# Keeping all expert weights resident in SBUF and moving the attention set-up from the Vector engine to the Pool engine

A Trainium2 kernel in raw Bass, reviewed for correctness before it was run.

## The reference

~~~python
import numpy as np
import jax
import jax.numpy as jnp
def _softmax(x, axis=-1):
    return jax.nn.softmax(x, axis=axis)
def _gelu(x):
    return jax.nn.gelu(x, approximate=True)
def _silu(x):
    return jax.nn.silu(x)
def _sigmoid(x):
    return jax.nn.sigmoid(x)
def _layernorm(x, axis=-1, eps=1e-05):
    m = jnp.mean(x, axis=axis, keepdims=True)
    v = jnp.var(x, axis=axis, keepdims=True)
    return (x - m) / jnp.sqrt(v + eps)
def _scatter_add(tgt, idx, src, axis=0):
    return tgt.at[idx].add(src)
def _segment_sum(src, seg, n):
    return jax.ops.segment_sum(src, seg, n)
kernel_name = 'mk_macaron_d1_jaxref_r8_874bb7'
def setup_inputs(seed: int=0):
    np.random.seed(seed)
    _w = jnp.asarray
    def _L0_attn_setup():
        import jax, jax.numpy as jnp
        import numpy as np
        B, T, C, NF = (8, 256, 128, 64)
        EPS = 1e-06
        def mmnorm(x):
            return x / (jnp.max(jnp.abs(x), axis=-1, keepdims=True) + EPS)
        def _scanner(y, x, freq_W, freq_b, out_W, out_b):
            z = jnp.concatenate([y, x], axis=-1)
            f = z @ freq_W + freq_b
            z = jnp.concatenate([jnp.sin(f), jnp.cos(f)], -1) @ out_W + out_b
            return mmnorm(z)
        key = jax.random.key(seed)
        ks = jax.random.split(key, 8)
        def w(k, shape, fan_in):
            return jax.random.normal(k, shape, jnp.float32) * (1.0 / np.sqrt(fan_in))
        return {'x': jax.random.normal(ks[0], (B, T, C), jnp.float32), 'attn_W': w(ks[1], (C, 2 * C), C), 'attn_b': jnp.zeros((2 * C,), jnp.float32), 'freq_W': w(ks[2], (2 * C, NF), 2 * C), 'freq_b': jnp.zeros((NF,), jnp.float32), 'out_W': w(ks[3], (2 * NF, C), 2 * NF), 'out_b': jnp.zeros((C,), jnp.float32), 'proj_W': w(ks[4], (C, C), C), 'proj_b': jnp.zeros((C,), jnp.float32), 'identity': jax.random.uniform(ks[5], (C,), jnp.float32)}
    _L0_attn_in = _L0_attn_setup()
    def _L0_ffn_setup():
        import jax, jax.numpy as jnp
        import numpy as np
        B, S, H, FF, E = (4, 512, 128, 512, 8)
        EPS = 1e-05
        key = jax.random.key(seed)
        ks = jax.random.split(key, 8)
        std = 0.02
        return {'x': jax.random.normal(ks[0], (B, S, H), jnp.float32), 'norm_weight': jnp.ones((H,), jnp.float32), 'router_w': jax.random.normal(ks[1], (E, H), jnp.float32) * std, 'router_b': jnp.zeros((E,), jnp.float32), 'fc1_w': jax.random.normal(ks[2], (E, FF, H), jnp.float32) * std, 'fc1_b': jnp.zeros((E, FF), jnp.float32), 'fc2_w': jax.random.normal(ks[3], (E, H, FF), jnp.float32) * std, 'fc2_b': jnp.zeros((E, H), jnp.float32)}
    _L0_ffn_in = _L0_ffn_setup()
    _d = {'L0_attn_x': _L0_attn_in['x'], 'L0_attn_attn_W': _L0_attn_in['attn_W'], 'L0_attn_attn_b': _L0_attn_in['attn_b'], 'L0_attn_freq_W': _L0_attn_in['freq_W'], 'L0_attn_freq_b': _L0_attn_in['freq_b'], 'L0_attn_out_W': _L0_attn_in['out_W'], 'L0_attn_out_b': _L0_attn_in['out_b'], 'L0_attn_proj_W': _L0_attn_in['proj_W'], 'L0_attn_proj_b': _L0_attn_in['proj_b'], 'L0_attn_identity': _L0_attn_in['identity'], 'L0_ffn_norm_weight': _L0_ffn_in['norm_weight'], 'L0_ffn_router_w': _L0_ffn_in['router_w'], 'L0_ffn_router_b': _L0_ffn_in['router_b'], 'L0_ffn_fc1_w': _L0_ffn_in['fc1_w'], 'L0_ffn_fc1_b': _L0_ffn_in['fc1_b'], 'L0_ffn_fc2_w': _L0_ffn_in['fc2_w'], 'L0_ffn_fc2_b': _L0_ffn_in['fc2_b']}
    _x0 = _d['L0_attn_x']
    _d['L0_attn_x'] = jax.random.normal(jax.random.fold_in(jax.random.key(seed), 1), (4, 512, 128), dtype=_x0.dtype)
    del _x0
    return _d
def reference(L0_attn_x, L0_attn_attn_W, L0_attn_attn_b, L0_attn_freq_W, L0_attn_freq_b, L0_attn_out_W, L0_attn_out_b, L0_attn_proj_W, L0_attn_proj_b, L0_attn_identity, L0_ffn_norm_weight, L0_ffn_router_w, L0_ffn_router_b, L0_ffn_fc1_w, L0_ffn_fc1_b, L0_ffn_fc2_w, L0_ffn_fc2_b):
    def _L0_attn_ref(x, attn_W, attn_b, freq_W, freq_b, out_W, out_b, proj_W, proj_b, identity):
        import jax, jax.numpy as jnp
        import numpy as np
        B, T, C, NF = (8, 256, 128, 64)
        EPS = 1e-06
        def mmnorm(x):
            return x / (jnp.max(jnp.abs(x), axis=-1, keepdims=True) + EPS)
        def _scanner(y, x, freq_W, freq_b, out_W, out_b):
            z = jnp.concatenate([y, x], axis=-1)
            f = z @ freq_W + freq_b
            z = jnp.concatenate([jnp.sin(f), jnp.cos(f)], -1) @ out_W + out_b
            return mmnorm(z)
        b, t, c = x.shape
        qv = x @ attn_W + attn_b
        q, v = (qv[..., :c], qv[..., c:])
        n = 1
        while n < t:
            prev = jnp.concatenate([jnp.broadcast_to(identity, (b, n, c)), q[:, :t - n]], axis=1)
            q = _scanner(prev, q, freq_W, freq_b, out_W, out_b)
            n *= 2
        Y = q * v
        return Y @ proj_W + proj_b
    def _L0_ffn_ref(x, norm_weight, router_w, router_b, fc1_w, fc1_b, fc2_w, fc2_b):
        import jax, jax.numpy as jnp
        import numpy as np
        B, S, H, FF, E = (4, 512, 128, 512, 8)
        EPS = 1e-05
        b, s, h = x.shape
        T = b * s
        e = router_w.shape[0]
        cap = T // e
        x_flat = x.reshape(T, h)
        xn = x_flat * jax.lax.rsqrt(jnp.mean(x_flat * x_flat, axis=-1, keepdims=True) + EPS) * norm_weight
        logits = xn @ router_w.T + router_b
        probs = jax.nn.softmax(logits, axis=-1)
        gates, idx = jax.lax.top_k(probs.T, cap)
        xe = xn[idx]
        hmid = jnp.einsum('ech,efh->ecf', xe, fc1_w) + fc1_b[:, None, :]
        hmid = jax.nn.gelu(hmid, approximate=False)
        ye = jnp.einsum('ecf,ehf->ech', hmid, fc2_w) + fc2_b[:, None, :]
        flat_idx = idx.reshape(-1)
        weighted = (ye * gates[..., None]).reshape(-1, h)
        out = jnp.zeros((T, h), x.dtype).at[flat_idx].add(weighted)
        gate_sums = jnp.zeros((T, 1), x.dtype).at[flat_idx].add(gates.reshape(-1, 1))
        out = out / jnp.maximum(gate_sums, 1e-09)
        return out.reshape(b, s, h)
    x = L0_attn_x
    x = x + 0.5 * _L0_ffn_ref(_layernorm(x, axis=-1), L0_ffn_norm_weight, L0_ffn_router_w, L0_ffn_router_b, L0_ffn_fc1_w, L0_ffn_fc1_b, L0_ffn_fc2_w, L0_ffn_fc2_b)
    x = x + _L0_attn_ref(_layernorm(x, axis=-1), L0_attn_attn_W, L0_attn_attn_b, L0_attn_freq_W, L0_attn_freq_b, L0_attn_out_W, L0_attn_out_b, L0_attn_proj_W, L0_attn_proj_b, L0_attn_identity)
    x = x + 0.5 * _L0_ffn_ref(_layernorm(x, axis=-1), L0_ffn_norm_weight, L0_ffn_router_w, L0_ffn_router_b, L0_ffn_fc1_w, L0_ffn_fc1_b, L0_ffn_fc2_w, L0_ffn_fc2_b)
    return x
_drawn_inputs = setup_inputs
def setup_inputs(seed=0):
    import zlib
    import numpy as np
    out = dict(_drawn_inputs(seed))
    spreads = {'L0_attn_attn_b': (0.0, 0.1),
     'L0_attn_freq_b': (0.0, 0.1),
     'L0_attn_out_b': (0.0, 0.1),
     'L0_attn_proj_b': (0.0, 0.1),
     'L0_ffn_norm_weight': (1.0, 0.2),
     'L0_ffn_router_b': (0.0, 0.763),
     'L0_ffn_fc1_b': (0.0, 0.441),
     'L0_ffn_fc2_b': (0.0, 0.1)}
    factors = {}
    for name, (base, spread) in spreads.items():
        noise = np.random.default_rng([zlib.crc32(name.encode()), seed]).standard_normal(out[name].shape)
        drawn = base * np.exp(spread * noise) if base else spread * noise
        out[name] = jnp.asarray(drawn.astype(out[name].dtype))
    for name, factor in factors.items():
        out[name] = (out[name] * factor).astype(out[name].dtype)
    return out
~~~

## The kernel before

This version passed the check below.

Parts that the change does not touch are left out, as marked.

~~~python
from contextlib import ExitStack
import numpy as np
import concourse.bass as bass
from concourse import mybir
BATCHES, SEQ, C = 4, 512, 128
P = 128
TOKENS = BATCHES * SEQ
TILES = TOKENS // P
TPB = SEQ // P
EXPERTS, FF = 8, 512
CAP = TOKENS // EXPERTS
FT = FF // P
CT = CAP // P
NF = 64
STEPS = (SEQ - 1).bit_length()
PAD = SEQ // 2
ROW = C + EXPERTS
BLOB = FF + FT * C + FT
LN_EPS, RMS_EPS, MM_EPS, GATE_EPS = 1e-5, 1e-5, 1e-6, 1e-9
PER_TURN = float(1.0 / (2.0 * np.pi))
ROUND = 1.5 * 2.0**23
TWO_PI = 6.283185
DIGITS = 8
SHIFTS = [26, 22, 18, 14, 10, 6, 2, 0]
SEGS = P // EXPERTS
ALU = mybir.AluOpType
ACT = mybir.ActivationFunctionType
# ... lines 28 to 31 left out
X = mybir.AxisListType.X
CF = {}
# ... lines 34 to 36 left out
CF_WIDTH = sum(w for _, w in CF.values())
# ... lines 38 to 59 left out
class Chain:
    def __init__(self, eng, sem):
        self.eng, self.sem, self.n, self.base = eng, sem, 0, 0
    def mark(self, ins):
        ins.then_inc(self.sem, 1)
        self.n += 1
    def wait(self):
        self.eng.wait_ge(self.sem, self.base + self.n)
    def link(self, ins):
        self.mark(ins)
        self.wait()
def build(nc, x, attn_w, attn_b, freq_w, freq_b, out_w, out_b, proj_w, proj_b, identity,
          norm_w, router_wt, router_b, blob, fc2_b, const_f, const_i, out):
    ctx = ExitStack()
    with ctx:
        def sb(name, shape, dt=F32):
            return ctx.enter_context(nc.sbuf_tensor(name, shape, dt))
        def sem(name):
            return ctx.enter_context(nc.semaphore(name))
        rows_dram = [nc.dram_tensor(f"rows{k}", [TOKENS, ROW], F32, kind="Internal").ap() for k in range(2)]
        acc_dram = [nc.dram_tensor(f"acc{k}", [TOKENS, C], F32, kind="Internal").ap() for k in range(2)]
        cf = sb("cf", [P, CF_WIDTH])
        ci = sb("ci", [P, 2 * DIGITS], I32)
        def const(name):
            o, w = CF[name]
            return cf[:, o:o + w]
        ident = const("ident")
        xres = sb("xres", [P, TILES, C])
        normed = sb("normed", [P, TILES, ROW])
        stats = sb("stats", [P, TILES, 6])
        mv = sb("mv", [P, TILES, 2])
        newton = sb("newton", [P, 3, TILES])
        newton_b = sb("newton_b", [P, TILES])
        shift_by = sb("shift_by", [P, TILES])
        norm_col = sb("norm_col", [P, 1])
# ... lines 95 to 123 left out
        gates_t = sb("gates_t", [P, P])
        same_bf = sb("same_bf", [P, P], BF16)
        before = sb("before", [P, EXPERTS * CT, P], BF16)
        token_in = sb("token_in", [P, EXPERTS * CT])
        token_f = sb("token_f", [P, EXPERTS * CT])
        token_i = sb("token_i", [P, EXPERTS * CT], I32)
        gate_sum = sb("gate_sum", [P, TILES])
        gate_cap = sb("gate_cap", [P, TILES])
        gate_rec = sb("gate_rec", [P, TILES])
        weights = sb("weights", [P, 2, BLOB])
        fc2_bias = sb("fc2_bias", [P, 2, C])
        taken = sb("taken", [P, EXPERTS, CT, ROW])
        taken_t = sb("taken_t", [P, 2, CAP])
        hidden = sb("hidden", [P, 2, FT, CAP])
        y_sum = sb("y_sum", [P, 2, CT, C])
        y_gated = sb("y_gated", [P, 4, CT, C])
        acc_sb = sb("acc_sb", [P, TILES, C])
        zeros = sb("zeros", [P, TPB * C])
        attn_w_sb = sb("attn_w_sb", [P, 2 * C])
        attn_b_sb = sb("attn_b_sb", [P, 2])
        freq_in = sb("freq_in", [P, 2, NF])
        freq_sb = sb("freq_sb", [P, 2, 2, NF])
        out_w_sb = sb("out_w_sb", [P, C])
        proj_w_sb = sb("proj_w_sb", [P, C])
        ident_col = sb("ident_col", [P, 1])
        rows3 = sb("rows3", [3, 3, C])
        rest3 = sb("rest3", [3, 2, 3 * C])
        parts3 = sb("parts3", [3, 3, 3 * C], BF16)
        pick3 = sb("pick3", [3, 2, 3 * C])
        bias3 = sb("bias3", [3, 3, C], BF16)
        ones3 = sb("ones3", [3, SEQ], BF16)
        q = sb("q", [P, BATCHES, PAD + SEQ])
        v = sb("v", [P, BATCHES, SEQ])
        turns = sb("turns", [P, 2, SEQ])
        frac = sb("frac", [P, 2, SEQ])
        waves = sb("waves", [P, 2, SEQ])
        q_tok = sb("q_tok", [P, 2, TPB, C])
        z_max = sb("z_max", [P, 2, TPB])
        z_rec = sb("z_rec", [P, 2, TPB])
        gated = sb("gated", [P, 2, SEQ])
        quad = ctx.enter_context(nc.psum_tensor("quad", [P, 4, SEQ], F32))
        bank = [ctx.enter_context(nc.psum_tensor(f"bank{i}", [P, SEQ], F32)) for i in range(4)]
        s_const = sem("s_const")
        s_x = [sem(f"s_x{b}") for b in range(BATCHES)]
        s_wts = sem("s_wts")
        s_zeros = sem("s_zeros")
        s_setup = sem("s_setup")
        s_attn_setup = sem("s_attn_setup")
        s_out = sem("s_out")
        s_dve = sem("s_dve")
        ffn = []
        for k in range(2):
            f = {}
            for n in ("normed", "normed_act", "shift", "norm_ps", "norm_t", "logit", "centred", "exp", "prob",
                      "prob_et", "prob_ps", "prob_t", "wide", "cand_ps", "enough", "digit_ps", "cnt", "cnt_ps",
                      "pcnt", "pcnt_ps", "owner", "rank_ps", "token_act", "token", "gates", "gsum_ps", "rows",
                      "take_ps", "take_t", "hid_ps", "hid", "y_ps", "y", "acc", "res",
                      "weights0", "weights1", *(f"taken{e}" for e in range(EXPERTS)),
                      *(f"back{b}" for b in range(BATCHES))):
                f[n] = sem(f"s{k}_{n}")
            ffn.append(f)
        a_shift = sem("a_shift")
        a_normed = sem("a_normed")
        a_normed_act = sem("a_normed_act")
        a_norm_ps = sem("a_norm_ps")
        a_norm_t = sem("a_norm_t")
        a_qv_ps = sem("a_qv_ps")
# ... lines 191 to 207 left out
        def _(sp):
            for b in range(BATCHES):
                tiles = slice(b * TPB, (b + 1) * TPB)
                sp.dma_start(xres[:, tiles, :], x_tiles[:, tiles, :]).then_inc(s_x[b], 16)
            sp.dma_start(cf[:, :], const_f).then_inc(s_const, 16)
            sp.dma_start(ci[:, :], const_i).then_inc(s_const, 16)
            sp.dma_start(norm_col[:, :], norm_w.rearrange("(p a) -> p a", a=1)).then_inc(s_const, 16)
            sp.dma_start(router_sb[:, :], router_wt).then_inc(s_const, 16)
            sp.dma_start(router_bias[:, :], router_b.rearrange("(a e) -> a e", a=1).to_broadcast([P, EXPERTS]))\
              .then_inc(s_const, 16)
            sp.dma_start(attn_w_sb[:, :], attn_w).then_inc(s_wts, 16)
            sp.dma_start(attn_b_sb[:, :], attn_b).then_inc(s_wts, 16)
            sp.dma_start(freq_in[:, :, :], freq_w.rearrange("(h p) n -> p h n", p=P)).then_inc(s_wts, 16)
            sp.dma_start(out_w_sb[:, :], out_w).then_inc(s_wts, 16)
            sp.dma_start(proj_w_sb[:, :], proj_w).then_inc(s_wts, 16)
            sp.dma_start(ident_col[:, :], identity.rearrange("(p a) -> p a", a=1)).then_inc(s_wts, 16)
            for half in range(2):
                sp.dma_start(rows3[:, 0, half * NF:(half + 1) * NF],
                             freq_b.rearrange("(a n) -> a n", a=1).to_broadcast([3, NF])).then_inc(s_wts, 16)
            for n, b in enumerate((out_b, proj_b)):
                sp.dma_start(rows3[:, 1 + n, :], b.rearrange("(a n) -> a n", a=1).to_broadcast([3, C]))\
                  .then_inc(s_wts, 16)
            def load_expert(f, e, par):
                sp.dma_start(weights[:, par, :], blob_e[bass.ds(e, 1), :, :].rearrange("a p n -> (a p) n"))\
                  .then_inc(f[f"weights{par}"], 16)
                sp.dma_start(fc2_bias[:, par, :], fc2_b[bass.ds(e, 1), :].to_broadcast([P, C]))\
                  .then_inc(f[f"weights{par}"], 16)
            for k in range(2):
                f = ffn[k]
                if k:
                    sp.wait_ge(ffn[0]["y"], EXPERTS)
                for par in range(2):
                    load_expert(f, par, par)
                sp.wait_ge(f["prob"], 1)
                sp.dma_start(rows_dram[k].rearrange("(t p) n -> p t n", p=P), normed[:, :, :]).then_inc(f["rows"], 16)
                for e in range(2, EXPERTS):
                    sp.wait_ge(f["y"], e - 1)
                    load_expert(f, e, e % 2)
                sp.wait_ge(f["acc"], 16 * BATCHES + 32 * EXPERTS)
                for b in range(BATCHES):
                    tiles = slice(b * TPB, (b + 1) * TPB)
                    sp.dma_start(acc_sb[:, tiles, :], acc_dram[k].rearrange("(t p) c -> p t c", p=P)[:, tiles, :])\
                      .then_inc(f[f"back{b}"], 16)
            for b in range(BATCHES):
                tiles = slice(b * TPB, (b + 1) * TPB)
                sp.wait_ge(ffn[1]["res"], b + 1)
                sp.dma_start(out_tiles[:, tiles, :], xres[:, tiles, :]).then_inc(s_out, 16)
            sp.wait_ge(s_out, 16 * BATCHES)
        @block.gpsimd
        def _(pool):
            nc.gpsimd.memset(zeros[:, :], 0.0).then_inc(s_zeros, 1)
            nc.gpsimd.memset(ones3[:, :], 1.0).then_inc(s_setup, 1)
            pool.wait_ge(s_wts, 16 * 10)
            nc.gpsimd.tensor_copy(q[:, :, 0:PAD], ident_col[:, :].rearrange("p (a b) -> p a b", a=1)
                                  .to_broadcast([P, BATCHES, PAD])).then_inc(s_attn_setup, 1)
            pool.wait_ge(s_zeros, 1)
            for k in range(2):
                for b in range(BATCHES):
                    pool.dma_start(acc_dram[k].rearrange("(p t) c -> p (t c)", p=P)[:, b * TPB * C:(b + 1) * TPB * C],
                                   zeros[:, :]).then_inc(ffn[k]["acc"], 16)
            def gather(f, k, e):
                pool.wait_ge(f["token"], e // 2 + 1)
                for c in range(CT):
                    n = e * CT + c
                    nc.gpsimd.indirect_dma_start(
                        out=taken[:, e, c, :], out_offset=None, in_=rows_dram[k],
                        in_offset=bass.IndirectOffsetOnAxis(ap=token_i[:, n:n + 1], axis=0))\
                      .then_inc(f[f"taken{e}"], 16)
            def scatter(f, k, e):
                pool.wait_ge(f["acc"], 16 * BATCHES + 32 * e)
                pool.wait_ge(f["y"], e + 1)
                for c in range(CT):
                    n = e * CT + c
                    nc.gpsimd.indirect_dma_start(
                        out=acc_dram[k], out_offset=bass.IndirectOffsetOnAxis(ap=token_i[:, n:n + 1], axis=0),
                        in_=y_gated[:, e % 4, c, :], in_offset=None, compute_op=ALU.add).then_inc(f["acc"], 16)
            for k in range(2):
                f = ffn[k]
                pool.wait_ge(f["rows"], 16)
                ahead = 4
                for e in range(ahead):
# ... lines 289 to 294 left out
        def _(act):
# ... lines 296 to 300 left out
            def ffn_act(k):
# ... lines 302 to 306 left out
                if k == 0:
                    act.wait_ge(s_const, 16 * 5)
                for b in range(BATCHES):
                    act.wait_ge(f["norm_ps"], b + 1)
# ... lines 311 to 319 left out
                for b in range(BATCHES):
                    tiles = slice(b * TPB, (b + 1) * TPB)
                    nc.scalar.activation(
                        prob_wide[:, tiles, :, :],
                        normed[:, tiles, C:ROW].rearrange("p t (e a) -> p t e a", a=1)
                        .to_broadcast([P, TPB, EXPERTS, SEGS]), ACT.Copy).then_inc(f["wide"], 1)
                act.wait_ge(f["prob_ps"], 1)
                nc.scalar.activation(prob_t[:, :], bank[0][:, 0:P], ACT.Copy).then_inc(f["prob_t"], 1)
                act.wait_ge(f["rank_ps"], 4)
                for m in range(2 * CT):
                    n = TILES - 2 * CT + m
                    nc.scalar.activation(before[:, n, 0:P - 1], quad[:, 3, m * P:(m + 1) * P - 1], ACT.Sign,
                                         bias=const("half")[:, m % CT:m % CT + 1], scale=-1.0,
                                         accum_out=token_in[:, n:n + 1])
                nc.scalar.activation(token_f[:, TILES - 2 * CT:TILES],
                                     quad[:, 3, :].rearrange("p (m t) -> p m t", t=P)[:, :, P - 1], ACT.Copy)\
                    .then_inc(f["token_act"], 1)
                for e in range(EXPERTS):
                    for half in range(2):
                        act.wait_ge(f["hid_ps"], 2 * e + half + 1)
                        for t in range(2):
                            ft = 2 * half + t
                            ins = nc.scalar.activation(
                                hidden[:, e % 2, ft, :], quad[:, 2 * (e % 2) + half, t * CAP:(t + 1) * CAP], ACT.Gelu,
                                bias=weights[:, e % 2, FF + FT * C + ft:FF + FT * C + ft + 1])
                        ins.then_inc(f["hid"], 1)
            ffn_act(0)
            nc.scalar.preload_act_table(ACT.Sin)
            act.wait_ge(a_shift, 1)
            normalise_odd(0, a_normed_act)
            normalise_odd(1, a_normed_act)
            for b in range(BATCHES):
                act.wait_ge(a_norm_ps, b + 1)
                if b >= 2:
# ... lines 354 to 360 left out
                nc.scalar.activation(v[:, b, :], bank[3][:, :], ACT.Identity,
                                     bias=attn_b_sb[:, 1:2]).then_inc(a_qv, 1)
            def copy_q(b, u):
                act.wait_ge(a_qt, u + 1)
                nc.scalar.activation(q[:, b, PAD:PAD + SEQ], bank[b % 2][:, :], ACT.Copy).then_inc(a_q, 1)
            def sines(b, u):
                act.wait_ge(a_frac, u + 1)
                nc.scalar.activation(waves[:, b % 2, :], frac[:, b % 2, :], ACT.Sin, scale=-TWO_PI)\
                  .then_inc(a_waves, 1)
            def whole_turns(b, u):
                act.wait_ge(a_f, u + 1)
                nc.scalar.activation(turns[:, b % 2, :], quad[:, b % 2, :], ACT.Copy, bias=ROUND).then_inc(a_turns, 1)
            for u in range(BATCHES):
                if u >= 3:
# ... lines 375 to 391 left out
        def _(dve):
            chain = Chain(dve, s_dve)
            link = chain.link
            def token_stats(b):
                for g in range(b * TPB, (b + 1) * TPB):
                    chain.mark(nc.vector.bn_stats(stats[:, g, :], xres[:, g, :]))
                chain.wait()
                for g in range(b * TPB, (b + 1) * TPB):
                    chain.mark(nc.vector.bn_aggr(mv[:, g, :], stats[:, g, :]))
            def inverse_root(mul, add, ready):
                val, y, y2 = newton[:, 0, :], newton[:, 1, :], newton[:, 2, :]
                link(nc.vector.tensor_scalar(val, mv[:, :, 1], mul, add, ALU.mult, ALU.add))
# ... lines 404 to 419 left out
            def ffn_dve(k):
                f = ffn[k]
                chain.wait()
                inverse_root(1.0 + RMS_EPS, LN_EPS * RMS_EPS, f["shift"])
                normalise_even(f["normed"])
                dve.wait_ge(f["logit"], BATCHES)
                link(nc.vector.tensor_tensor(
                    logits[:, :, :], bank[2][:, 0:P].rearrange("p (t e) -> p t e", e=EXPERTS),
                    router_bias[:, :].rearrange("p (a e) -> p a e", a=1).to_broadcast([P, TILES, EXPERTS]), ALU.add))
                link(nc.vector.tensor_reduce(tok_max[:, :], logits[:, :, :], X, ALU.max))
                nc.vector.tensor_tensor(logits[:, :, :], logits[:, :, :], over_tiles(tok_max[:, :]),
                                        ALU.subtract).then_inc(f["centred"], 1)
                dve.wait_ge(f["exp"], 1)
                link(nc.vector.tensor_reduce(tok_sum[:, :], expd[:, :, :], X, ALU.add))
                link(nc.vector.reciprocal(tok_rec[:, :], tok_sum[:, :]))
                nc.vector.tensor_tensor(normed[:, :, C:ROW], expd[:, :, :], over_tiles(tok_rec[:, :]),
                                        ALU.mult).then_inc(f["prob"], 1)
                nc.vector.tensor_tensor(
                    prob_et[:, :, :], expd[:, :, :].rearrange("p t e -> p e t"),
                    tok_rec[:, :].rearrange("p (a t) -> p a t", a=1).to_broadcast([P, EXPERTS, TILES]),
                    ALU.mult).then_inc(f["prob_et"], 1)
                link(nc.vector.memset(prefix[:, :], 0))
                dve.wait_ge(f["cand_ps"], 1)
                link(nc.vector.tensor_tensor(cand[:, :], prefix[:, :], ci[:, 0:1], ALU.bitwise_or))
                for d in range(DIGITS):
# ... lines 445 to 450 left out
                    if not last:
                        link(nc.vector.tensor_tensor(cand[:, :], prefix[:, :], ci[:, d + 1:d + 2], ALU.bitwise_or))
                    dve.wait_ge(f["digit_ps"], d + 1)
                    link(nc.vector.tensor_scalar(digit[:, :], bank[1][:, 0:1], -1.0, None, ALU.add))
                    shift = ci[:, DIGITS + d:DIGITS + d + 1]
# ... lines 456 to 460 left out
                thr = prefix[:, :].bitcast(F32)
                dve.wait_ge(f["prob_t"], 1)
                chain.mark(nc.vector.tensor_scalar(above[:, :], prob_t[:, :], thr, None, ALU.is_gt, ALU.add,
                                                   accum_out=tile_cnt[:, 0:1]))
                nc.vector.tensor_scalar(equal[:, :], prob_t[:, :], thr, None, ALU.is_equal, ALU.add,
                                        accum_out=tile_cnt[:, 1:2]).then_inc(f["cnt"], 1)
                dve.wait_ge(f["cnt"], 1)
                link(nc.vector.tensor_tensor_scan(equal_rank[:, :], equal[:, :], equal[:, :], 0.0,
                                                  ALU.add, ALU.bypass))
                dve.wait_ge(f["cnt_ps"], 1)
                link(nc.vector.tensor_scalar(allowed[:, :], bank[1][:, 8:9], -1.0, float(CAP), ALU.mult, ALU.add))
                link(nc.vector.tensor_tensor(allowed[:, :], allowed[:, :], bank[1][:, 9:10], ALU.subtract))
                link(nc.vector.scalar_tensor_tensor(picked_eq[:, :], equal_rank[:, :], allowed[:, :], equal[:, :],
                                                    ALU.is_le, ALU.mult))
                nc.vector.scalar_tensor_tensor(picked[:, :], picked_eq[:, :], 1.0, above[:, :], ALU.mult, ALU.add,
                                               accum_out=tile_cnt[:, 2:3]).then_inc(f["pcnt"], 1)
                dve.wait_ge(f["pcnt"], 1)
                nc.vector.tensor_tensor(gates_t[:, :], prob_t[:, :], picked[:, :], ALU.mult).then_inc(f["gates"], 1)
                link(nc.vector.tensor_tensor_scan(rank[:, :], picked[:, :], picked[:, :], 0.0, ALU.add, ALU.bypass))
                dve.wait_ge(f["pcnt_ps"], 1)
                first_slot = bank[1][:, 16:17]
                for par in range(2):
# ... lines 483 to 486 left out
                nc.vector.scalar_tensor_tensor(owner[:, :], const("slot"), first_slot, own[:, :],
                                               ALU.is_ge, ALU.mult).then_inc(f["owner"], 1)
                for n in range(4):
                    cols = slice(4 * n, 4 * n + 4)
                    if n < 3:
                        dve.wait_ge(f["rank_ps"], n + 1)
                        ranks = quad[:, n, :].rearrange("p (m t) -> p m t", t=P)
                        chain.mark(nc.vector.tensor_copy(token_f[:, cols], ranks[:, :, P - 1]))
                        for m in range(2 * CT):
                            chain.mark(nc.vector.tensor_scalar(
                                before[:, 4 * n + m, 0:P - 1], ranks[:, m, 0:P - 1],
                                const("part")[:, m % CT:m % CT + 1], None,
                                ALU.is_le, ALU.add, accum_out=token_in[:, 4 * n + m:4 * n + m + 1]))
                        chain.wait()
                    else:
                        dve.wait_ge(f["token_act"], 1)
                        link(nc.vector.tensor_scalar(token_in[:, cols], token_in[:, cols], 0.5, (P - 1) / 2,
                                                     ALU.mult, ALU.add))
                    nc.vector.tensor_tensor(token_i[:, cols], token_f[:, cols], token_in[:, cols],
                                            ALU.add).then_inc(f["token"], 1)
                dve.wait_ge(f["gsum_ps"], 1)
                link(nc.vector.tensor_scalar(gate_cap[:, :], bank[3][:, 0:TILES], GATE_EPS, None, ALU.max))
                link(nc.vector.reciprocal(gate_rec[:, :], gate_cap[:, :]))
                link(nc.vector.tensor_scalar(gate_sum[:, :], gate_rec[:, :], 0.5, None, ALU.mult))
                def evacuate(e):
                    dve.wait_ge(f["take_ps"], e + 1)
                    nc.vector.tensor_scalar(taken_t[:, e % 2, :], bank[e % 2][:, 0:CAP], norm_col[:, 0:1], None,
                                            ALU.mult).then_inc(f["take_t"], 1)
                def output(e):
                    dve.wait_ge(f["y_ps"], e + 1)
                    if e >= 4:
                        dve.wait_ge(f["acc"], 16 * BATCHES + 32 * (e - 3))
                    link(nc.vector.tensor_tensor(
                        y_sum[:, e % 2, :, :], bank[2 + e % 2][:, 0:CAP].rearrange("p (a c) -> p a c", a=CT),
                        fc2_bias[:, e % 2, :].rearrange("p (a c) -> p a c", a=1).to_broadcast([P, CT, C]), ALU.add))
                    for c in range(CT):
                        ins = nc.vector.tensor_scalar(y_gated[:, e % 4, c, :], y_sum[:, e % 2, c, :],
                                                      taken[:, e, c, C + e:C + e + 1], None, ALU.mult)
                    ins.then_inc(f["y"], 1)
                if k == 0:
                    attention_setup()
                evacuate(0)
                for e in range(1, EXPERTS):
                    evacuate(e)
                    if e >= 2:
                        output(e - 2)
                output(EXPERTS - 2)
                output(EXPERTS - 1)
            def residual(k, b):
                f = ffn[k]
                dve.wait_ge(f[f"back{b}"], 16)
                for g in range(b * TPB, (b + 1) * TPB):
                    ins = nc.vector.scalar_tensor_tensor(xres[:, g, :], acc_sb[:, g, :], gate_sum[:, g:g + 1],
                                                         xres[:, g, :], ALU.mult, ALU.add)
                    if g < (b + 1) * TPB - 1:
                        chain.mark(ins)
                ins.then_inc(f["res"], 1)
                dve.wait_ge(f["res"], b + 1)
            def attention_setup():
                dve.wait_ge(s_wts, 16 * 10)
                for h in range(2):
                    for d in range(2):
                        nc.vector.tensor_scalar(freq_sb[:, h, d, :], freq_in[:, h, :], PER_TURN, None, ALU.mult)
                link(nc.vector.tensor_scalar(rows3[:, 0, :], rows3[:, 0, :], PER_TURN, None, ALU.mult))
                link(nc.vector.tensor_tensor(rows3[:, 0, :], rows3[:, 0, :], const("quarter")[0:3, :], ALU.add))
                rows_flat = rows3[:, :, :].rearrange("p a c -> p (a c)")
                link(nc.vector.tensor_copy(parts3[:, 0, :], rows_flat))
                link(nc.vector.tensor_tensor(rest3[:, 0, :], rows_flat, parts3[:, 0, :], ALU.subtract))
                link(nc.vector.tensor_copy(parts3[:, 1, :], rest3[:, 0, :]))
                link(nc.vector.tensor_tensor(rest3[:, 1, :], rest3[:, 0, :], parts3[:, 1, :], ALU.subtract))
                link(nc.vector.tensor_copy(parts3[:, 2, :], rest3[:, 1, :]))
                third = const("third")
                link(nc.vector.tensor_scalar(pick3[:, 0, :], parts3[:, 0, :], third[0:3, 0:1], None, ALU.mult))
                link(nc.vector.scalar_tensor_tensor(pick3[:, 1, :], parts3[:, 1, :], third[0:3, 1:2], pick3[:, 0, :],
                                                    ALU.mult, ALU.add))
                nc.vector.scalar_tensor_tensor(bias3[:, :, :].rearrange("p a c -> p (a c)"), parts3[:, 2, :],
                                               third[0:3, 2:3], pick3[:, 1, :], ALU.mult, ALU.add)\
                    .then_inc(s_attn_setup, 1)
            for b in range(BATCHES):
                dve.wait_ge(s_x[b], 16)
                token_stats(b)
            dve.wait_ge(s_const, 16 * 5)
            nc.vector.tensor_copy(ranks_bf[:, :, P - 1], const("base"))
            nc.vector.tensor_copy(same_bf[:, :], const("same")).then_inc(s_setup, 1)
            ffn_dve(0)
            for b in range(BATCHES):
                residual(0, b)
                token_stats(b)
            chain.wait()
            inverse_root(1.0, LN_EPS, a_shift)
            normalise_even(a_normed)
            def fractions(b, u, first=False):
                dve.wait_ge(a_turns, u + 1)
                if not first:
                    dve.wait_ge(a_waves, u - 1)
                nc.vector.scalar_tensor_tensor(frac[:, b % 2, :], turns[:, b % 2, :], -ROUND, quad[:, b % 2, :],
                                               ALU.add, ALU.subtract).then_inc(a_frac, 1)
            def unit_norm(b, u, first=False):
                z = quad[:, 2 + b % 2, :].rearrange("p (t c) -> p t c", c=C)
                dve.wait_ge(a_z, u + 1)
                link(nc.vector.tensor_reduce(z_max[:, b % 2, :], z, X, ALU.max, apply_absolute_value=True))
                link(nc.vector.tensor_scalar(z_max[:, b % 2, :], z_max[:, b % 2, :], MM_EPS, None, ALU.add))
                link(nc.vector.reciprocal(z_rec[:, b % 2, :], z_max[:, b % 2, :]))
                if not first:
                    dve.wait_ge(a_qt, u - 1)
                nc.vector.tensor_tensor(
                    q_tok[:, b % 2, :, :], z,
                    z_rec[:, b % 2, :].rearrange("p (t a) -> p t a", a=1).to_broadcast([P, TPB, C]),
                    ALU.mult).then_inc(a_qtok, 1)
            for u in range(BATCHES):
                fractions(u, u, first=u < 2)
# ... lines 598 to 610 left out
            def add_projected(b):
                dve.wait_ge(a_proj, b + 1)
                link(nc.vector.tensor_tensor(
                    xres[:, b * TPB:(b + 1) * TPB, :], bank[2 + b % 2][:, :].rearrange("p (t c) -> p t c", c=C),
                    xres[:, b * TPB:(b + 1) * TPB, :], ALU.add))
                token_stats(b)
            for b in range(BATCHES):
                dve.wait_ge(a_q, units - BATCHES + b + 1)
                if b >= 2:
                    dve.wait_ge(a_proj, b - 1)
                nc.vector.tensor_tensor(gated[:, b % 2, :], q[:, b, PAD:PAD + SEQ], v[:, b, :],
                                        ALU.mult).then_inc(a_gated, 1)
                if b >= 1:
                    add_projected(b - 1)
# ... lines 625 to 629 left out
        def _(pe):
            def transposes(b, ready, ps_free=None):
                for t in range(TPB):
                    ins = nc.tensor.transpose(bank[b % 2][:, t * P:(t + 1) * P], normed[:, b * TPB + t, 0:C], ident)
                ins.then_inc(ready, 1)
            def ffn_pe(k):
# ... lines 636 to 675 left out
                for e in range(EXPERTS):
                    quarter = slice(32 * (e // 2), 32 * (e // 2) + 32)
                    for c in range(CT):
                        n = e * CT + c
                        ins = nc.tensor.matmul(quad[:, n // 4, (n % 4) * P:(n % 4 + 1) * P],
                                               owner[quarter, c * P:(c + 1) * P], ranks_bf[quarter, e % 2, :],
                                               start=True, stop=True)
                    if e % 2:
                        ins.then_inc(f["rank_ps"], 1)
                def take(e):
                    pe.wait_ge(f[f"taken{e}"], 32)
                    for c in range(CT):
                        ins = nc.tensor.transpose(bank[e % 2][:, c * P:(c + 1) * P], taken[:, e, c, 0:C], ident)
                    ins.then_inc(f["take_ps"], 1)
                def fc1(e):
                    pe.wait_ge(f["take_t"], e + 1)
                    pe.wait_ge(f[f"weights{e % 2}"], 32 * (e // 2 + 1))
                    for ft in range(FT):
                        ins = nc.tensor.matmul(quad[:, 2 * (e % 2) + ft // 2, (ft % 2) * CAP:(ft % 2 + 1) * CAP],
                                               weights[:, e % 2, ft * P:(ft + 1) * P], taken_t[:, e % 2, :],
                                               start=True, stop=True)
                        if ft % 2:
                            ins.then_inc(f["hid_ps"], 1)
                def fc2(e):
                    for c in range(CT):
                        for ft in range(FT):
                            if c == 0 and ft % 2 == 0:
                                pe.wait_ge(f["hid"], 2 * e + ft // 2 + 1)
                            ins = nc.tensor.matmul(bank[2 + e % 2][:, c * P:(c + 1) * P],
                                                   hidden[:, e % 2, ft, c * P:(c + 1) * P],
                                                   weights[:, e % 2, FF + ft * C:FF + (ft + 1) * C],
                                                   start=ft == 0, stop=ft == FT - 1)
                    ins.then_inc(f["y_ps"], 1)
                pe.wait_ge(f["token"], 4)
                take(0)
                for e in range(EXPERTS):
                    if e + 1 < EXPERTS:
                        take(e + 1)
                    fc1(e)
                    if e:
                        fc2(e - 1)
                fc2(EXPERTS - 1)
            pe.wait_ge(s_const, 16 * 5)
            pe.wait_ge(s_setup, 2)
            ffn_pe(0)
# ... lines 721 to 731 left out
            def phases(b, u, shift, first=False):
# ... lines 733 to 742 left out
                nc.tensor.matmul(f_ps, freq_sb[:, 0, :, :].rearrange("p d n -> p (d n)"),
                                 q[:, b, bass.ds(PAD - shift, SEQ)], start=False, stop=False)
                nc.tensor.matmul(f_ps, bias3[:, 0, :], ones3[:, :], start=False, stop=True).then_inc(a_f, 1)
            def row_bias(dst, which):
                nc.tensor.matmul(dst, ones3[:, 0:P], bias3[:, which:which + 1, :].to_broadcast([3, TPB, C]),
                                 start=True, stop=False)
            def scanned(b, u, first=False):
# ... lines 750 to 753 left out
                for t in range(TPB):
                    nc.tensor.matmul(z_ps[:, t * P:(t + 1) * P], waves[:, b % 2, t * P:(t + 1) * P], out_w_sb[:, :],
                                     start=t == 0, stop=False, skip_group_check=True)
                nc.tensor.matmul(z_ps, ones3[:, 0:P], bias3[:, 1:2, :].to_broadcast([3, TPB, C]),
                                 start=False, stop=True, skip_group_check=True).then_inc(a_z, 1)
            def back(b, u, first=False):
                pe.wait_ge(a_qtok, u + 1)
                if not first:
                    pe.wait_ge(a_q, u - 1)
                for t in range(TPB):
                    ins = nc.tensor.transpose(bank[b % 2][:, t * P:(t + 1) * P], q_tok[:, b % 2, t, :], ident)
                ins.then_inc(a_qt, 1)
            pe.wait_ge(s_attn_setup, 2)
            for u in range(BATCHES):
                phases(u, u, 1, first=True)
                if u >= 1:
                    scanned(u - 1, u - 1, first=u < 3)
                if u >= 2:
                    back(u - 2, u - 2, first=True)
            with pe.Fori(1, STEPS) as s:
                shift = pe.snap(1 << s, min_val=2, max_val=PAD)
                for b in range(BATCHES):
                    u = s * BATCHES + b
# ... lines 777 to 792 left out
_INS = ["x", "attn_w", "attn_b", "freq_w", "freq_b", "out_w", "out_b", "proj_w", "proj_b", "identity",
        "norm_w", "router_wt", "router_b", "blob", "fc2_b", "const_f", "const_i"]
def kernel(L0_attn_x, L0_attn_attn_W, L0_attn_attn_b, L0_attn_freq_W, L0_attn_freq_b, L0_attn_out_W, L0_attn_out_b,
# ... lines 796 to 810 left out
    for name, a in zip(_INS, data):
        a = np.ascontiguousarray(a)
        arrays[f"in_{name}"] = a
        args.append(nc.dram_tensor(f"in_{name}", a.shape, mybir.dt.from_np(a.dtype), kind="ExternalInput").ap())
    out = nc.dram_tensor("out", (BATCHES, SEQ, C), F32, kind="ExternalOutput").ap()
# ... lines 816 to 819 left out
~~~

## The change

The feed-forward layer runs twice with the same weights, so the change loads all eight experts' blobs and output biases into SBUF once instead of streaming them through two slots in each pass. Each expert gets its own semaphore, and the second pass needs no weight traffic. The attention constants (padding columns of `q`, scaled frequency weights, three-way bf16 split of the bias rows) are now prepared on the otherwise idle Pool engine, which takes that chain off the Vector engine's path before the expert loop.

~~~diff
--- before.py
+++ after.py
@@ -79,11 +79,12 @@
         rows_dram = [nc.dram_tensor(f"rows{k}", [TOKENS, ROW], F32, kind="Internal").ap() for k in range(2)]
         acc_dram = [nc.dram_tensor(f"acc{k}", [TOKENS, C], F32, kind="Internal").ap() for k in range(2)]
         cf = sb("cf", [P, CF_WIDTH])
         ci = sb("ci", [P, 2 * DIGITS], I32)
+        def at_const(name):
+            return CF[name][0], CF[name][0] + CF[name][1]
         def const(name):
-            o, w = CF[name]
-            return cf[:, o:o + w]
+            return cf[:, slice(*at_const(name))]
         ident = const("ident")
         xres = sb("xres", [P, TILES, C])
         normed = sb("normed", [P, TILES, ROW])
         stats = sb("stats", [P, TILES, 6])
@@ -129,10 +130,10 @@
         token_i = sb("token_i", [P, EXPERTS * CT], I32)
         gate_sum = sb("gate_sum", [P, TILES])
         gate_cap = sb("gate_cap", [P, TILES])
         gate_rec = sb("gate_rec", [P, TILES])
-        weights = sb("weights", [P, 2, BLOB])
-        fc2_bias = sb("fc2_bias", [P, 2, C])
+        weights = sb("weights", [P, EXPERTS, BLOB])
+        fc2_bias = sb("fc2_bias", [P, EXPERTS, C])
         taken = sb("taken", [P, EXPERTS, CT, ROW])
         taken_t = sb("taken_t", [P, 2, CAP])
         hidden = sb("hidden", [P, 2, FT, CAP])
         y_sum = sb("y_sum", [P, 2, CT, C])
@@ -148,9 +149,9 @@
         ident_col = sb("ident_col", [P, 1])
         rows3 = sb("rows3", [3, 3, C])
         rest3 = sb("rest3", [3, 2, 3 * C])
         parts3 = sb("parts3", [3, 3, 3 * C], BF16)
-        pick3 = sb("pick3", [3, 2, 3 * C])
+        pick3 = sb("pick3", [3, 3, 3 * C])
         bias3 = sb("bias3", [3, 3, C], BF16)
         ones3 = sb("ones3", [3, SEQ], BF16)
         q = sb("q", [P, BATCHES, PAD + SEQ])
         v = sb("v", [P, BATCHES, SEQ])
@@ -166,8 +167,11 @@
         s_const = sem("s_const")
         s_x = [sem(f"s_x{b}") for b in range(BATCHES)]
         s_wts = sem("s_wts")
         s_zeros = sem("s_zeros")
+        s_fc2_bias = sem("s_fc2_bias")
+        s_expert = [sem(f"s_expert{e}") for e in range(EXPERTS)]
+        s_pool = sem("s_pool")
         s_setup = sem("s_setup")
         s_attn_setup = sem("s_attn_setup")
         s_out = sem("s_out")
         s_dve = sem("s_dve")
@@ -177,9 +181,9 @@
             for n in ("normed", "normed_act", "shift", "norm_ps", "norm_t", "logit", "centred", "exp", "prob",
                       "prob_et", "prob_ps", "prob_t", "wide", "cand_ps", "enough", "digit_ps", "cnt", "cnt_ps",
                       "pcnt", "pcnt_ps", "owner", "rank_ps", "token_act", "token", "gates", "gsum_ps", "rows",
                       "take_ps", "take_t", "hid_ps", "hid", "y_ps", "y", "acc", "res",
-                      "weights0", "weights1", *(f"taken{e}" for e in range(EXPERTS)),
+                      *(f"taken{e}" for e in range(EXPERTS)),
                       *(f"back{b}" for b in range(BATCHES))):
                 f[n] = sem(f"s{k}_{n}")
             ffn.append(f)
         a_shift = sem("a_shift")
@@ -226,24 +230,18 @@
                              freq_b.rearrange("(a n) -> a n", a=1).to_broadcast([3, NF])).then_inc(s_wts, 16)
             for n, b in enumerate((out_b, proj_b)):
                 sp.dma_start(rows3[:, 1 + n, :], b.rearrange("(a n) -> a n", a=1).to_broadcast([3, C]))\
                   .then_inc(s_wts, 16)
-            def load_expert(f, e, par):
-                sp.dma_start(weights[:, par, :], blob_e[bass.ds(e, 1), :, :].rearrange("a p n -> (a p) n"))\
-                  .then_inc(f[f"weights{par}"], 16)
-                sp.dma_start(fc2_bias[:, par, :], fc2_b[bass.ds(e, 1), :].to_broadcast([P, C]))\
-                  .then_inc(f[f"weights{par}"], 16)
             for k in range(2):
                 f = ffn[k]
-                if k:
-                    sp.wait_ge(ffn[0]["y"], EXPERTS)
-                for par in range(2):
-                    load_expert(f, par, par)
                 sp.wait_ge(f["prob"], 1)
                 sp.dma_start(rows_dram[k].rearrange("(t p) n -> p t n", p=P), normed[:, :, :]).then_inc(f["rows"], 16)
-                for e in range(2, EXPERTS):
-                    sp.wait_ge(f["y"], e - 1)
-                    load_expert(f, e, e % 2)
+                if k == 0:
+                    sp.dma_start(fc2_bias[:, :, :].rearrange("p e c -> p (e c)"),
+                                 fc2_b.rearrange("(a e) c -> a (e c)", a=1).to_broadcast([P, EXPERTS * C]))\
+                      .then_inc(s_fc2_bias, 16)
+                    for e in range(EXPERTS):
+                        sp.dma_start(weights[:, e, :], blob_e[e, :, :]).then_inc(s_expert[e], 16)
                 sp.wait_ge(f["acc"], 16 * BATCHES + 32 * EXPERTS)
                 for b in range(BATCHES):
                     tiles = slice(b * TPB, (b + 1) * TPB)
                     sp.dma_start(acc_sb[:, tiles, :], acc_dram[k].rearrange("(t p) c -> p t c", p=P)[:, tiles, :])\
@@ -252,20 +250,42 @@
                 tiles = slice(b * TPB, (b + 1) * TPB)
                 sp.wait_ge(ffn[1]["res"], b + 1)
                 sp.dma_start(out_tiles[:, tiles, :], xres[:, tiles, :]).then_inc(s_out, 16)
             sp.wait_ge(s_out, 16 * BATCHES)
+        def attention_setup(chain):
+            g = nc.gpsimd
+            chain.eng.wait_ge(s_const, 16 * 5)
+            chain.eng.wait_ge(s_wts, 16 * 10)
+            g.tensor_copy(q[:, :, 0:PAD], ident_col[:, :].rearrange("p (a b) -> p a b", a=1)
+                          .to_broadcast([P, BATCHES, PAD])).then_inc(s_attn_setup, 1)
+            for d in range(2):
+                g.tensor_scalar(freq_sb[:, :, d, :], freq_in[:, :, :], PER_TURN, None, ALU.mult)\
+                    .then_inc(s_attn_setup, 1)
+            chain.link(g.tensor_scalar(rows3[:, 0, :], rows3[:, 0, :], PER_TURN, None, ALU.mult))
+            chain.link(g.tensor_tensor(rows3[:, 0, :], rows3[:, 0, :], cf[0:3, slice(*at_const("quarter"))], ALU.add))
+            rest = rows3[:, :, :].rearrange("p a c -> p (a c)")
+            for n in range(3):
+                chain.link(g.tensor_copy(parts3[:, n, :], rest))
+                if n < 2:
+                    chain.link(g.tensor_tensor(rest3[:, n, :], rest, parts3[:, n, :], ALU.subtract))
+                    rest = rest3[:, n, :]
+            third = cf[0:3, slice(*at_const("third"))]
+            for n in range(3):
+                chain.link(g.tensor_scalar(pick3[:, n, :], parts3[:, n, :], third[:, n:n + 1], None, ALU.mult))
+            chain.link(g.tensor_tensor(pick3[:, 0, :], pick3[:, 0, :], pick3[:, 1, :], ALU.add))
+            g.tensor_tensor(bias3[:, :, :].rearrange("p a c -> p (a c)"), pick3[:, 0, :], pick3[:, 2, :], ALU.add)\
+                .then_inc(s_attn_setup, 1)
         @block.gpsimd
         def _(pool):
+            chain = Chain(pool, s_pool)
             nc.gpsimd.memset(zeros[:, :], 0.0).then_inc(s_zeros, 1)
             nc.gpsimd.memset(ones3[:, :], 1.0).then_inc(s_setup, 1)
-            pool.wait_ge(s_wts, 16 * 10)
-            nc.gpsimd.tensor_copy(q[:, :, 0:PAD], ident_col[:, :].rearrange("p (a b) -> p a b", a=1)
-                                  .to_broadcast([P, BATCHES, PAD])).then_inc(s_attn_setup, 1)
             pool.wait_ge(s_zeros, 1)
             for k in range(2):
                 for b in range(BATCHES):
                     pool.dma_start(acc_dram[k].rearrange("(p t) c -> p (t c)", p=P)[:, b * TPB * C:(b + 1) * TPB * C],
                                    zeros[:, :]).then_inc(ffn[k]["acc"], 16)
+            attention_setup(chain)
             def gather(f, k, e):
                 pool.wait_ge(f["token"], e // 2 + 1)
                 for c in range(CT):
                     n = e * CT + c
@@ -340,9 +360,9 @@
                         for t in range(2):
                             ft = 2 * half + t
                             ins = nc.scalar.activation(
                                 hidden[:, e % 2, ft, :], quad[:, 2 * (e % 2) + half, t * CAP:(t + 1) * CAP], ACT.Gelu,
-                                bias=weights[:, e % 2, FF + FT * C + ft:FF + FT * C + ft + 1])
+                                bias=weights[:, e, FF + FT * C + ft:FF + FT * C + ft + 1])
                         ins.then_inc(f["hid"], 1)
             ffn_act(0)
             nc.scalar.preload_act_table(ACT.Sin)
             act.wait_ge(a_shift, 1)
@@ -517,15 +537,15 @@
                     if e >= 4:
                         dve.wait_ge(f["acc"], 16 * BATCHES + 32 * (e - 3))
                     link(nc.vector.tensor_tensor(
                         y_sum[:, e % 2, :, :], bank[2 + e % 2][:, 0:CAP].rearrange("p (a c) -> p a c", a=CT),
-                        fc2_bias[:, e % 2, :].rearrange("p (a c) -> p a c", a=1).to_broadcast([P, CT, C]), ALU.add))
+                        fc2_bias[:, e, :].rearrange("p (a c) -> p a c", a=1).to_broadcast([P, CT, C]), ALU.add))
                     for c in range(CT):
                         ins = nc.vector.tensor_scalar(y_gated[:, e % 4, c, :], y_sum[:, e % 2, c, :],
                                                       taken[:, e, c, C + e:C + e + 1], None, ALU.mult)
                     ins.then_inc(f["y"], 1)
                 if k == 0:
-                    attention_setup()
+                    dve.wait_ge(s_fc2_bias, 16)
                 evacuate(0)
                 for e in range(1, EXPERTS):
                     evacuate(e)
                     if e >= 2:
@@ -541,28 +561,8 @@
                     if g < (b + 1) * TPB - 1:
                         chain.mark(ins)
                 ins.then_inc(f["res"], 1)
                 dve.wait_ge(f["res"], b + 1)
-            def attention_setup():
-                dve.wait_ge(s_wts, 16 * 10)
-                for h in range(2):
-                    for d in range(2):
-                        nc.vector.tensor_scalar(freq_sb[:, h, d, :], freq_in[:, h, :], PER_TURN, None, ALU.mult)
-                link(nc.vector.tensor_scalar(rows3[:, 0, :], rows3[:, 0, :], PER_TURN, None, ALU.mult))
-                link(nc.vector.tensor_tensor(rows3[:, 0, :], rows3[:, 0, :], const("quarter")[0:3, :], ALU.add))
-                rows_flat = rows3[:, :, :].rearrange("p a c -> p (a c)")
-                link(nc.vector.tensor_copy(parts3[:, 0, :], rows_flat))
-                link(nc.vector.tensor_tensor(rest3[:, 0, :], rows_flat, parts3[:, 0, :], ALU.subtract))
-                link(nc.vector.tensor_copy(parts3[:, 1, :], rest3[:, 0, :]))
-                link(nc.vector.tensor_tensor(rest3[:, 1, :], rest3[:, 0, :], parts3[:, 1, :], ALU.subtract))
-                link(nc.vector.tensor_copy(parts3[:, 2, :], rest3[:, 1, :]))
-                third = const("third")
-                link(nc.vector.tensor_scalar(pick3[:, 0, :], parts3[:, 0, :], third[0:3, 0:1], None, ALU.mult))
-                link(nc.vector.scalar_tensor_tensor(pick3[:, 1, :], parts3[:, 1, :], third[0:3, 1:2], pick3[:, 0, :],
-                                                    ALU.mult, ALU.add))
-                nc.vector.scalar_tensor_tensor(bias3[:, :, :].rearrange("p a c -> p (a c)"), parts3[:, 2, :],
-                                               third[0:3, 2:3], pick3[:, 1, :], ALU.mult, ALU.add)\
-                    .then_inc(s_attn_setup, 1)
             for b in range(BATCHES):
                 dve.wait_ge(s_x[b], 16)
                 token_stats(b)
             dve.wait_ge(s_const, 16 * 5)
@@ -688,12 +688,13 @@
                         ins = nc.tensor.transpose(bank[e % 2][:, c * P:(c + 1) * P], taken[:, e, c, 0:C], ident)
                     ins.then_inc(f["take_ps"], 1)
                 def fc1(e):
                     pe.wait_ge(f["take_t"], e + 1)
-                    pe.wait_ge(f[f"weights{e % 2}"], 32 * (e // 2 + 1))
+                    if k == 0:
+                        pe.wait_ge(s_expert[e], 16)
                     for ft in range(FT):
                         ins = nc.tensor.matmul(quad[:, 2 * (e % 2) + ft // 2, (ft % 2) * CAP:(ft % 2 + 1) * CAP],
-                                               weights[:, e % 2, ft * P:(ft + 1) * P], taken_t[:, e % 2, :],
+                                               weights[:, e, ft * P:(ft + 1) * P], taken_t[:, e % 2, :],
                                                start=True, stop=True)
                         if ft % 2:
                             ins.then_inc(f["hid_ps"], 1)
                 def fc2(e):
@@ -702,9 +703,9 @@
                             if c == 0 and ft % 2 == 0:
                                 pe.wait_ge(f["hid"], 2 * e + ft // 2 + 1)
                             ins = nc.tensor.matmul(bank[2 + e % 2][:, c * P:(c + 1) * P],
                                                    hidden[:, e % 2, ft, c * P:(c + 1) * P],
-                                                   weights[:, e % 2, FF + ft * C:FF + (ft + 1) * C],
+                                                   weights[:, e, FF + ft * C:FF + (ft + 1) * C],
                                                    start=ft == 0, stop=ft == FT - 1)
                     ins.then_inc(f["y_ps"], 1)
                 pe.wait_ge(f["token"], 4)
                 take(0)
@@ -762,9 +763,9 @@
                     pe.wait_ge(a_q, u - 1)
                 for t in range(TPB):
                     ins = nc.tensor.transpose(bank[b % 2][:, t * P:(t + 1) * P], q_tok[:, b % 2, t, :], ident)
                 ins.then_inc(a_qt, 1)
-            pe.wait_ge(s_attn_setup, 2)
+            pe.wait_ge(s_attn_setup, 4)
             for u in range(BATCHES):
                 phases(u, u, 1, first=True)
                 if u >= 1:
                     scanned(u - 1, u - 1, first=u < 3)
~~~

## The check

The check is the build for the chip, then a run in the instruction-level simulator with its race detector on. The run must end, and the outputs must be finite and agree with the reference within bounds. The ways it can end:

A. it passes
B. a data race: two accesses to the same memory (SBUF, PSUM or DRAM) that nothing orders, a PSUM bank conflict among them
C. a semaphore race: a wait that different increments can meet, or an increment or clear that is not ordered with a wait and can change what the wait sees
D. deadlock or hang: instructions wait on each other for ever, whether the build finds the cycle, the simulator stops, or the run times out
E. NaN or inf turns up in an output or on the way
F. wrong values: finite, but they differ from the reference by more than the check allows
G. a read of memory that was never written or still holds another tile's data, or an access out of bounds
H. the build refuses the kernel: no space, an operand or instruction that the hardware rules do not allow, or a check of the builder such as low-precision accumulation
I. the chip stops the program with an error

## The review, before the run

**Weights and their waits.** SP issues one DMA per expert, `.then_inc(s_expert[e], 16)`, inside `if k == 0`. PE waits `s_expert[e]` for 16 in `fc1(e)` when `k == 0`. One increment of 16 meets one wait of 16, with no sharing. `fc2(e)` follows `fc1(e)` on PE. ACT reads the fc1 bias column only after `hid_ps`, which PE raises after its wait. In the second pass nothing rewrites the slots, so the first wait still covers all readers. The old write-after-read hazard on the two slots is gone. Every index moved from `e % 2` to `e`: fc1, fc2, the Gelu bias and `fc2_bias`.

**fc2_bias.** A single DMA fills `[P, 1024]` from the row-major `(8, 128)` tensor, so column `e*128+c` is right. PE no longer covers it, but DVE has its own `dve.wait_ge(s_fc2_bias, 16)` before the first `output`.

**Deadlock.** SP reaches the loads after `f["prob"]`, which DVE raises well before it waits on `s_fc2_bias`. Pool's set-up waits only on input DMAs and its own `s_pool`. No cycle is found.

**The removed SP wait on `ffn[0]["y"]`.** It guarded only weight slots. In pass 1, the `acc_sb` reload comes after `ffn[1]["prob"]`. DVE raises that after `residual(0, b)` and the `chain.wait()` that covers its marked reads of `acc_sb`.

**Attention set-up counts.** `s_attn_setup` gets 1 from the `q` copy, 2 from the `freq_sb` loop and 1 from `bias3`. PE waits for 4, the full total. `s_wts` has 6 + 2 + 2 = 10 DMAs and `s_const` has 5; both full counts are awaited before Pool reads `rows3`, `freq_in`, `ident_col` and `cf`.

**Pool to Pool ordering.** The Trainium skill's "GPSIMD Engine Reference" says consecutive Pool instructions are no barrier between cores. Each dependent step here goes through `chain.link`, which marks and waits. The unlinked operations write `q`, `freq_sb` and `bias3`, which Pool never reads.

**Lost DVE wait on `s_wts`.** DVE's old wait could have ordered `attn_w_sb` or `attn_b_sb` for later engines. Pool still waits on `s_wts` before any gather. Each gather raises `taken{e}`, PE waits on it, and `take_ps` and `hid_ps` carry the order to DVE and ACT.

**DVE without the set-up.** The second pass already ran from `gate_sum` straight to `evacuate(0)` with no set-up between, so no link inside the old set-up was needed there.

**Numerics.** The split loop gives the same parts and rests as before, and `rest` advances correctly. With `third` selecting one part per row, two adds equal the old fused form. All `h` and `d` of `freq_sb` are written, and all three `pick3` planes are written before use.

**Build.** Weights grow from 8,224 to 32,896 bytes per partition, `fc2_bias` from 1,024 to 4,096, and `pick3` by 1,536. The buffers in view, with `prob_wide` inferred at 8 KiB, sum to about 160 KiB. The omitted ones plausibly add 20 to 30 KiB, against about 208 KiB usable. Semaphores rise by six to roughly 133 of the 256 on the core, of which some are reserved. Pool touches no PSUM, and its operands all start at partition 0.

**Least trusted place.** The Pool instructions with mixed fp32 and bf16 operands and a pointer scalar, `third[:, n:n + 1]`, deserve the least trust, since the builder could restrict such forms on that engine. The author uses only `tensor_scalar`, `tensor_tensor` and `tensor_copy`, and avoids the fused form there. The omitted part of the SBUF allocation comes second.

Chances: A 87%, B 3%, C 1%, D 1%, E 1%, F 2%, G 1%, H 4%, I 0%.

Forecast: A

## The result

The version failed with a data race.

~~~text
PsumBankConflict: PSUM bank conflict (core 0): PE WRITE(bank3) and the earlier DVE READ(bank3) both use PSUM bank 7, partitions 0-31, and nothing orders them: the earlier instruction is DVE instruction #170 and engine PE is only synchronized with DVE instructions through #169. Two engines may not access one 2048-byte PSUM bank within the same 32-partition quadrant at the same time, reads included and whether or not their bytes overlap (here partitions 0-127 on DVE and 0-127 on PE): the bank is one single-ported RAM per partition and the hardware does not arbitrate. On trn2 the NEFF runs to completion and NRT reports TRAINIUM_NC_ERROR_TYPE_PSUM_COLLISION (NRT_EXEC_COMPLETED_WITH_ERR, code 1004), a colliding read can return corrupted data and a colliding Activation or DVE write is mostly dropped; measured for every pairing of a PE write, an Activation read or write and a DVE read or write in one block, clean across quadrants and across banks. Order the two with a semaphore wait, or put them on different banks. (neuron-cc's scheduler fences such pairs, in a pass concourse does not run; Tile serializes the accesses to each PSUM bank.)
Prior Instruction I-942 : DVE TensorTensor wait:S[s0_acc]>=128 out=[dt.float32@y_sum_set+256:[[512, 128], [1, 256]]] in=[dt.float32@bank3_set:[[512, 128], [1, 256]], dt.float32@fc2_bias_set+640:[[1024, 128], [0, 2], [1, 128]]] op=AluOpType.add  update:S[s_dve]++1
Current Instruction I-1783 :  PE Matmult wait:S[s0_hid]>=15 out=[dt.float32@bank3_set:[[512, 128], [1, 128]]] in=[dt.float32@weights_set+7708:[[8224, 128], [1, 128]], dt.float32@hidden_set+1024:[[2048, 128], [1, 128]]] start_tensor_calc=True stop_tensor_calc=False tile_size=(128, 128) tile_position=(0, 0) 
~~~

## The repair

A later version passed the same check. Against the failing version:

~~~diff
--- before.py
+++ after.py
@@ -692,18 +692,20 @@
                     if k == 0:
                         pe.wait_ge(s_expert[e], 16)
                     for ft in range(FT):
                         ins = nc.tensor.matmul(quad[:, 2 * (e % 2) + ft // 2, (ft % 2) * CAP:(ft % 2 + 1) * CAP],
                                                weights[:, e, ft * P:(ft + 1) * P], taken_t[:, e % 2, :],
                                                start=True, stop=True)
                         if ft % 2:
                             ins.then_inc(f["hid_ps"], 1)
                 def fc2(e):
+                    if e >= 2:
+                        pe.wait_ge(f["y"], e - 1)
                     for c in range(CT):
                         for ft in range(FT):
                             if c == 0 and ft % 2 == 0:
                                 pe.wait_ge(f["hid"], 2 * e + ft // 2 + 1)
                             ins = nc.tensor.matmul(bank[2 + e % 2][:, c * P:(c + 1) * P],
                                                    hidden[:, e % 2, ft, c * P:(c + 1) * P],
                                                    weights[:, e, FF + ft * C:FF + (ft + 1) * C],
                                                    start=ft == 0, stop=ft == FT - 1)
                     ins.then_inc(f["y_ps"], 1)
~~~

## Why

The old weight streaming did two jobs. In the version that passed, SP ran `sp.wait_ge(f["y"], e - 1)` before `load_expert(f, e, e % 2)`, and PE waited for that load in `fc1(e)` with `pe.wait_ge(f[f"weights{e % 2}"], 32 * (e // 2 + 1))`. For e = 7 the load needed `y` at 6, so DVE had finished `output(0)` to `output(5)`. `fc1(7)` needed `weights1` at 128, which is reached only when expert 7's two DMAs have landed. PE therefore ran `fc1(7)`, and later `fc2(7)`, after `output(5)` had read its bank. The change deletes this route. The new `s_expert[e]` wait depends on no output.

`fc2(e)` writes `bank[2 + e % 2]`, and `output(e)` on DVE reads it. So `fc2(e)` reuses the bank that `output(e - 2)` reads, and no direct wait joined the two.

For e = 2 to 6 another route remains. PE runs `fc1(e + 1)` before `fc2(e)`, and `fc1(e + 1)` waits for `take_t` at e + 2, which `evacuate(e + 1)` raises. On DVE, `output(e - 2)` stands in trip e of the loop and `evacuate(e + 1)` opens trip e + 1. The bank has been read by then.

The last call, `fc2(EXPERTS - 1)`, has no `fc1(8)` before it. The newest DVE event PE has waited for is `evacuate(7)`, through `take_t` at 8. In DVE code order `evacuate(7)` comes just before `output(5)`. The waits on `hid` lead to ACT and from there back to PE's own `hid_ps`, so they add nothing about `output(5)`.

The message gives the same numbers.
- The DVE instruction reads `fc2_bias_set+640`, and 640 = 5 × 128, so e = 5. Its wait `S[s0_acc]>=128` is 16 × 4 + 32 × (5 − 3).
- The PE instruction reads `weights_set+7708`, and 7 × 1028 + 512 = 7708, so e = 7 with `ft` = 0. Its wait of 15 is 2 × 7 + 0 + 1.
- Both use `bank3`, since 2 + 5 % 2 and 2 + 7 % 2 are both 3.
- PE is synchronized through #169 and the add is #170. `evacuate` issues one compute instruction, and the next one in DVE code order is the add of `output(5)`, so #169 fits `evacuate(7)`.

The add is also held until the scatters of experts 0 and 1 have been counted in `acc`. Whether PE is held by them too, through the gather that raises `taken7`, cannot be read here, since that part of the Pool loop is left out.

The repair adds `if e >= 2:` and `pe.wait_ge(f["y"], e - 1)` at the head of `fc2`. For e = 7 it asks for `y` at 6. The sixth increment comes from the last instruction of `output(5)`, after its linked add, so the read has finished. This is a real ordering and a cure, not a silenced check. By the argument above it does work only for e = 7; for e = 2 to 6 the bank's order holds already. It cannot wait in a circle: `output(5)` needs `y_ps` at 6, from `fc2(5)`, which PE has issued before `fc2(7)`, and the scatters of experts 0 and 1, which wait for `y` at 1 and 2, raised by earlier outputs. The diff changes nothing else.

The resident weights and the Pool set-up stayed as they were, and the repaired version passed, so neither had to be undone; what was missing is the order that the deleted streaming had carried. The second pass runs the same loops and has the same gap by reading. The report stops at the first pass, so a failure there was not run.

## On a chip

Yes, it could do harm on a chip: the Trainium skill's "PSUM — Partial Sum Buffer" says a TensorE write that meets a VectorE access in one bank and quadrant raises `PSUM_COLLISION` (status 1004) and that colliding readers mostly get wrong data. By the code, a delayed `output(5)` could also read expert 7's product in place of expert 5's without any collision. How often the two would meet on hardware was not run.

## The review in hindsight

The review looked at what the weight slots protected and stopped there. "The old write-after-read hazard on the two slots is gone" is true, and of the wait at the pass boundary it says "It guarded only weight slots". It never took up the deleted in-pass wait `sp.wait_ge(f["y"], e - 1)`, and so assumed without checking that nothing else leaned on it.

It did ask the right question of another deleted wait, under "Lost DVE wait on `s_wts`", and traced what still carried that order. The same question put to `y` leads to the bank: `output` reads `bank[2 + e % 2]`, `fc2` writes it two experts later, and `fc2` waits only on `hid`. Counting the remaining order through `take_t` for each e would have shown it hold up to e = 6 and break at `fc2(EXPERTS - 1)`, where no later `fc1` stands in front. The review lists no PSUM bank of the expert loop with its reader and next writer; B got 3%.

## What to carry to other kernels

When a change removes a load or its wait, list everything that the wait ordered by way of other engines, not only the buffer it filled. For each PSUM bank in a rotation, name the last reader and the next writer and find the wait that still joins them. Work out the last trip of a software pipeline separately: its drain steps may lack the later stage whose wait covers the earlier trips. A wait on the last reader's completion, placed directly at the bank's writer, does not depend on how another buffer is fed.
